# A change to a kernel

A Trainium2 kernel in raw Bass. Each change is traced through the code before it is run; then its result is given, and at the end why.

## The inputs

From the reference program:

~~~python
kernel_name = 'mk_cond_seq_d2_seqx_r4_3ef755'
~~~

The reference program's inputs, by name, type and shape:

~~~text
x: float32 [16, 256, 256]
itok_B_6_14: int32 [16]
itok_B_34_63: int32 [16]
fside_Bx16xSxS_0: float32 [16, 16, 256, 256]
mask_Bx1xSxS_bk0: bool [16, 1, 256, 256]
L0_cond_ln_g: float32 [256]
L0_cond_ln_b: float32 [256]
L0_cond_subj_emb: float32 [32, 64]
L0_cond_hyp_w1: float32 [64, 128]
L0_cond_hyp_b1: float32 [128]
L0_cond_hyp_w2: float32 [128, 128]
L0_cond_hyp_b2: float32 [128]
L0_cond_sty_w1: float32 [128, 64]
L0_cond_sty_b1: float32 [64]
L0_cond_sty_w2: float32 [64, 512]
L0_cond_sty_b2: float32 [512]
L0_cond_router_w: float32 [256, 8]
L0_cond_exp_w1: float32 [8, 256, 1024]
L0_cond_exp_b1: float32 [8, 1024]
L0_cond_exp_w2: float32 [8, 1024, 256]
L0_cond_exp_b2: float32 [8, 256]
L1_cond_W_ada: float32 [256, 512]
L1_cond_b_ada: float32 [512]
L1_cond_Wq: float32 [256, 256]
L1_cond_bq: float32 [256]
L1_cond_Wk: float32 [256, 256]
L1_cond_bk: float32 [256]
L1_cond_Wv: float32 [256, 256]
L1_cond_bv: float32 [256]
L1_cond_Wo: float32 [256, 256]
L1_cond_bo: float32 [256]
L1_cond_W1: float32 [256, 1024]
L1_cond_b1: float32 [1024]
L1_cond_W2: float32 [1024, 256]
L1_cond_b2: float32 [256]
L1_cond_g2: float32 [256]
L1_cond_beta2: float32 [256]
~~~

## The kernel

This version passes the check below. Parts that the changes do not touch are left out, as marked.

~~~python
from contextlib import ExitStack
import numpy as np
import concourse.bass as bass
from concourse import mybir
F32 = mybir.dt.float32
F32R = mybir.dt.float32r
I32 = mybir.dt.int32
U32 = mybir.dt.uint32
U8 = mybir.dt.uint8
ALU = mybir.AluOpType
ACT = mybir.ActivationFunctionType
X = mybir.AxisListType.X
P = 128
B, T, D = 16, 256, 256
J = T // P
C = D // P
E, FF = 8, 1024
F = FF // P
K = 2
H, HD = 16, 16
SUBJ, SE, SH = 32, 64, 128
REGION = B * T + P
TILES = (K * B * T - P) // P + E
# ... lines 24 to 28 left out
IDENT, BELOW, ONES, SLOT, TILE_NO, REGION_ROW, SPREAD, CONSTS = 0, 128, 256, 384, 392, 464, 472, 728
class Steps:
    def __init__(self, eng, sem, base=0):
        self.eng, self.sem, self.at = eng, sem, base
    def did(self, instruction):
        self.at = self.at + 1
        instruction.then_inc(self.sem, 1)
    def then(self, instruction):
        self.did(instruction)
        self.eng.wait_ge(self.sem, self.at)
    def then_alone(self, instruction):
        self.did(instruction)
        wait_alone(self.eng, self.sem, self.at)
def wait_alone(eng, sem, value):
    if isinstance(value, int):
        eng.wait_ge(sem, value)
    else:
        value = eng.to_reg(value)
        eng.wait_ge(sem, 1)
        eng.wait_ge(sem, value)
def wait_free(eng, sem, value, alone=False):
    if isinstance(value, int):
        if value > 0:
            eng.wait_ge(sem, value)
    elif alone:
        wait_alone(eng, sem, value)
    else:
        eng.wait_ge(sem, value)
def exists(n):
    return not isinstance(n, int) or 0 <= n < B
# ... lines 59 to 69 left out
def spread(ap, shape, at):
    return ap.unsqueeze(at).to_broadcast(shape)
def condition_and_route(nc, ctx, io, keep):
    sems = {}
    def sem(name):
        if name not in sems:
            sems[name] = ctx.enter_context(nc.semaphore(name))
        return sems[name]
    def sb(name, shape, dt=F32):
        return ctx.enter_context(nc.sbuf_tensor(name, shape, dt))
    def bank(name):
        return ctx.enter_context(nc.psum_tensor(name, [P, 512], F32))
# ... lines 82 to 85 left out
    slot8 = const[:, SLOT:SLOT + E]
    region_row = const[:, REGION_ROW:REGION_ROW + E]
    gates, out_row = keep["gates"], keep["out_row"]
# ... lines 89 to 92 left out
    xin = [sb(f"xin{i}", [P, J, D]) for i in range(2)]
    row_stats = sb("row_stats", [P, J, 6])
    row_mv = sb("row_mv", [P, J, 2])
    row_rstd = sb("row_rstd", [P, J])
    col_stats = sb("col_stats", [P, C, 6])
    col_mv = sb("col_mv", [P, C, 2])
    col_rstd = sb("col_rstd", [P, C])
    col_scale = sb("col_scale", [P, C])
    col_mean_s = sb("col_mean_s", [P, C])
    col_shift = sb("col_shift", [P, C])
    minus_half = sb("minus_half", [P, 2])
    gamma = sb("gamma", [P, C, B])
    beta = sb("beta", [P, C, B])
    columns = sb("columns", [P, 2, C * T])
    hT, h2T = [columns[:, i, :].rearrange("p (c t) -> p c t", c=C) for i in range(2)]
    token_rows = sb("token_rows", [P, 2, J * D])
    h2 = [token_rows[:, i, :].rearrange("p (j d) -> p j d", j=J) for i in range(2)]
    logits = sb("logits", [P, J, E])
    best = sb("best", [P, J, E])
    best_at = sb("best_at", [P, J, E], U32)
    gap = sb("gap", [P, J])
    gap_exp = sb("gap_exp", [P, J])
    gap_sum = sb("gap_sum", [P, J])
    chosen = sb("chosen", [P, K, J])
    onehot = sb("onehot", [P, K * J, E])
    picked = sb("picked", [P, J, E])
    count = sb("count", [P, E])
    rank_base = sb("rank_base", [P, J, E])
    count_mid = sb("count_mid", [P, E])
    rank_sel = sb("rank_sel", [P, K * J, E])
    row_f = sb("row_f", [P, K * J])
    row_i = [sb(f"row_i{i}", [P, K * J], U32) for i in range(2)]
    chosen_all = sb("chosen_all", [P, B, K * J])
    row_all = sb("row_all", [P, B, K * J])
# ... lines 127 to 135 left out
    htok = [xin[0][:, i, :] for i in range(2)]
    y = xin[1][:, 0, :]
# ... lines 138 to 149 left out
    ps_logit, ps_rank, ps_back = ps_th0, ps_th1, ps_y
# ... lines 151 to 156 left out
    def w1_piece(e, k):
        start = (k % C) * FF + (k // C) * 512
        return w1[:, bass.ds(e, 1), start:start + 512].rearrange("p e n -> p (e n)")
    def w2_piece(e, k):
        return w2[:, bass.ds(e, 1), k * 512:(k + 1) * 512].rearrange("p e n -> p (e n)")
    block = ctx.enter_context(nc.Block())
    @block.sync
    def _(sp):
        sp.dma_start(const[:], io["const"]).then_inc(consts_in, 16)
        sp.dma_start(vec[:], io["vec"]).then_inc(consts_in, 16)
        for i in range(2):
            sp.dma_start(xin[i][:], x_rows[i]).then_inc(sem(f"x_in{i}"), 16)
# ... lines 169 to 176 left out
        with sp.Fori(1, B // 2) as i:
            for par in range(2):
                wait_alone(sp, sem("xn_ready"), J * (2 * i + par - 1))
                sp.dma_start(xin[par][:], x_rows[bass.ds(2 * i + par, 1)].rearrange("b p j d -> p (b j) d")
                             ).then_inc(sem(f"x_in{par}"), 16)
        for par in range(2):
            sp.wait_ge(sem(f"row_sent{par}"), 16 * K * J * (B // 2))
        sp.wait_ge(sem("pad_sent"), 16 * E)
        sp.wait_ge(sem("tables_ready"), 1)
        def expert_of(t):
            return sp.value_load(tile_tab[0:1, 0, bass.ds(t, 1)], min_val=0, max_val=E - 1)
        def load(tile):
            wait_free(sp, sem("tile_turned"), tile.t - 1, alone=True)
            row = sp.value_load(tile_tab[0:1, 1, bass.ds(tile.t, 1)], min_val=0, max_val=E * REGION - P)
            sp.dma_start(htok[tile.par], dispatch[bass.ds(row, P), :]).then_inc(sem(f"tile_in{tile.par}"), 16)
        def load_b1(tile):
            wait_free(sp, sem("hid_ready"), 2 * (tile.t - 1), alone=True)
            row = io["b1"][bass.ds(expert_of(tile.t), 1), :].rearrange("e n -> (e n)")
            sp.dma_start(b1[tile.par][:], row.partition_broadcast(P)).then_inc(sem(f"b1_in{tile.par}"), 16)
        def load_b2(tile):
            wait_free(sp, sem("y_ready"), tile.t - 1, alone=True)
            row = io["b2"][bass.ds(expert_of(tile.t), 1), :].rearrange("e n -> (e n)")
            sp.dma_start(b2[tile.par][:], row.partition_broadcast(P)).then_inc(sem(f"b2_in{tile.par}"), 16)
        def store(t):
            sp.wait_ge(sem("y_ready"), t + 1)
            sp.dma_start(expert_out[bass.ds(t * P, P), :], y).then_inc(sem("y_sent"), 16)
# ... lines 203 to 215 left out
    def _(pool):
# ... lines 217 to 220 left out
        pool.indirect_dma_start(cond["emb"][0:B, :], None, io["subj_emb"],
                                bass.IndirectOffsetOnAxis(ap=cond["ids"][:, 0:1], axis=0),
                                bounds_check=SUBJ - 1, oob_is_err=False).then_inc(sem("emb_in"), 16)
        def row_rsqrt(b):
            pool.wait_ge(sem("row_var_ready"), b + 1)
            if not (isinstance(b, int) and b == 0):
                pool.wait_ge(sem("xn_ready"), J * b)
            pool.tensor_tensor(row_rstd[:], row_mv[:, :, 1], minus_half[:, 0:J], ALU.pow).then_inc(sem("row_rstd_ready"), 1)
        def col_rsqrt(b):
            pool.wait_ge(sem("col_var_ready"), b + 1)
            pool.tensor_tensor(col_rstd[:], col_mv[:, :, 1], minus_half[:, 0:C], ALU.pow).then_inc(sem("col_rstd_ready"), 1)
        def send_rows(b, par):
            wait_alone(pool, sem("row_i_ready"), b + 1)
            wait_alone(pool, sem("h2_ready"), b + 1)
            for k in range(K):
                for j in range(J):
                    q = k * J + j
                    pool.indirect_dma_start(dispatch, bass.IndirectOffsetOnAxis(ap=row_i[par][:, q:q + 1], axis=0),
                                            h2[par][:, j, :], None,
                                            bounds_check=E * REGION - 1, oob_is_err=False).then_inc(sem(f"row_sent{par}"), 16)
        def step(i, par, rows, cols, routed):
            b = 2 * i + par
            if rows:
                row_rsqrt(b)
            if cols:
                col_rsqrt(b - 1)
            if routed:
# ... lines 248 to 251 left out
        for e in range(E):
            pool.indirect_dma_start(dispatch, bass.IndirectOffsetOnAxis(ap=pad_i[:, e:e + 1], axis=0),
# ... lines 254 to 256 left out
        def body(tile):
            if a_tile(tile.t):
                e = pool.value_load(tile_tab[0:1, 0, bass.ds(tile.t, 1)], min_val=0, max_val=E - 1)
                for k in range(PARTS):
                    wait_alone(pool, sem("w2_upper"), PARTS * tile.t + k + 1)
                    pool.tensor_tensor(w2_part["lo"][:, k, :], w2_piece(e, k), w2_part["hi"][:, k, :].bitcast(F32),
                                       ALU.subtract).then_inc(sem("w2_split"), 1)
        tile_loop(pool, body)
    @block.scalar
    def _(act):
        cond_scalar(nc, act, cond, vec, sem)
        def load_experts(b):
            for dst, src in ((w1, io["w1"]), (w2, io["w2"])):
                dst, src = [ap.rearrange("p e (i n) -> p (e i) n", i=2)[:, bass.ds(b, 1), :] for ap in (dst[:], src)]
                act.dma_start(dst, src).then_inc(sem("w_in"), 16)
        def step(i, par, rows, cols, routed):
            b = 2 * i + par
            if rows:
                load_experts(b)
            if routed:
                act.wait_ge(sem("gap_ready"), b - 1)
                act.activation(gap_exp[:], gap[:], ACT.Exp).then_inc(sem("gap_exp_ready"), 1)
            if rows:
                act.wait_ge(sem("xnT_done"), b + 1)
                if not (isinstance(b, int) and b == 0):
                    act.wait_ge(sem("h2T_ready"), b)
                for c in range(C):
                    act.activation(hT[:, c, :], ps_t[:, c * T:(c + 1) * T], ACT.Identity, bias=vec[:, LN_B + c:LN_B + c + 1],
                                   scale=vec[:, LN_G + c:LN_G + c + 1]).then_inc(sem("hT_ready"), 1)
            if cols:
                p = 1 - par
                own = i if par else i - 1
                act.wait_ge(sem("back_done"), b)
                if not (isinstance(own, int) and own == 0):
                    act.wait_ge(sem(f"row_sent{p}"), 16 * K * J * own)
# ... lines 292 to 302 left out
        def upper_w1(t):
            e = act.value_load(tile_tab[0:1, 0, bass.ds(t, 1)], min_val=0, max_val=E - 1)
            for k in range(PARTS):
                wait_free(act, sem("w1_used"), PARTS * (t - 1) + k + 1, alone=True)
                act.activation(w1_part["hi"][:, k, :], w1_piece(e, k), ACT.Copy).then_inc(sem("w1_upper"), 1)
        def upper_w2(t):
            e = act.value_load(tile_tab[0:1, 0, bass.ds(t, 1)], min_val=0, max_val=E - 1)
            for k in range(PARTS):
                wait_free(act, sem("w2_used"), PARTS * (t - 1) + k + 1, alone=True)
# ... lines 312 to 325 left out
    def _(pe):
# ... lines 327 to 329 left out
        def step(i, par, rows, cols, routed):
            b = 2 * i + par
            if routed:
                pe.wait_ge(sem("picked_ready"), b - 1)
                pe.matmul(ps_rank[:, 0:J * E], below, picked[:].rearrange("p j e -> p (j e)"), start=True, stop=True)
                pe.matmul(ps_rank[:, J * E:2 * J * E], ones, picked[:].rearrange("p j e -> p (j e)"),
                          start=True, stop=True).then_inc(sem("rank_done"), 1)
            if rows:
                pe.wait_ge(sem("xn_ready"), J * (b + 1))
                if not (isinstance(b, int) and b == 0):
                    pe.wait_ge(sem("hT_ready"), C * b)
# ... lines 341 to 343 left out
                last.then_inc(sem("xnT_done"), 1)
            if cols:
                pe.wait_ge(sem("h2T_ready"), b)
                if not (isinstance(b, int) and b == 1):
                    pe.wait_ge(sem("logits_taken"), b - 1)
                for j in range(J):
                    for c in range(C):
                        last = pe.matmul(ps_logit[:, j * E:(j + 1) * E], h2T[:, c, j * P:(j + 1) * P], router[:, c, :],
                                         start=(c == 0), stop=(c == C - 1))
                last.then_inc(sem("logits_done"), 1)
                if not (isinstance(b, int) and b == 1):
                    pe.wait_ge(sem("h2_ready"), b - 1)
                for j in range(J):
                    for c in range(C):
                        last = pe.transpose(ps_back[:, j * D + c * P:j * D + (c + 1) * P], h2T[:, c, j * P:(j + 1) * P], ident)
                last.then_inc(sem("back_done"), 1)
        xin_n = keep["xn"]
        pipeline(pe, step)
        def turn_in(tile):
            t = tile.t
            pe.wait_ge(sem(f"tile_in{tile.par}"), 16 * (tile.before + 1))
            if isinstance(t, int) and t == 0:
                pe.wait_ge(sem("h2_ready"), B)
                pe.wait_ge(sem("hT_ready"), C * B)
            else:
                pe.wait_ge(sem("htokT_split"), t)
            for c in range(C):
                last = pe.transpose(ps_t[:, c * P:(c + 1) * P], htok[tile.par][:, c * P:(c + 1) * P], ident)
            last.then_inc(sem("tile_turned"), 1)
        def up(t):
            pe.wait_ge(sem("htokT_split"), t + 1)
            for k in range(PARTS):
                i, c = k // C, k % C
                pe.wait_ge(sem("w1_split"), PARTS * t + k + 1)
                if c == 0:
                    wait_free(pe, sem("hid_ready"), 2 * t + i - 1)
                for n, (a, b) in enumerate(PASSES):
                    last = pe.matmul(ps_h[i][:, :], htokT[a][:, c, :], w1_part[b][:, k, :],
                                     start=(c == 0 and n == 0), stop=(c == C - 1 and n == 2))
                last.then_inc(sem("w1_used"), 1)
        def turn_hidden(t):
            pe.wait_ge(sem("hid_ready"), 2 * (t + 1))
            wait_free(pe, sem("hidT_split"), 2 * t)
            for f in range(F):
                last = pe.transpose(ps_th[f // 4][:, (f % 4) * P:(f % 4 + 1) * P], hid[:, f * P:(f + 1) * P], ident)
            last.then_inc(sem("hid_turned"), 1)
        def down(t):
            pe.wait_ge(sem("hidT_split"), 2 * (t + 1))
            wait_free(pe, sem("y_ready"), t)
            for k in range(PARTS):
                pe.wait_ge(sem("w2_split"), PARTS * t + k + 1)
                for f in (2 * k, 2 * k + 1):
                    for n, (a, b) in enumerate(PASSES):
                        last = pe.matmul(ps_y[:, 0:D], hidT[a][:, f * P:(f + 1) * P], w2_part[b][:, k, (f % 2) * D:(f % 2 + 1) * D],
                                         start=(f == 0 and n == 0), stop=(f == F - 1 and n == 2))
                last.then_inc(sem("w2_used"), 1)
        def body(tile):
            t = tile.t
            if a_tile(t - 1):
                turn_hidden(t - 1)
            if a_tile(t):
                up(t)
            if a_tile(t + 1):
                turn_in(tile.ahead(1))
            if a_tile(t - 1):
                down(t - 1)
        tile_loop(pe, body)
    @block.vector
    def _(dve):
        xn = keep["xn"]
        dve.wait_ge(consts_in, consts_need)
# ... lines 415 to 512 stand in the diff
        s.then(dve.tensor_tensor(tiles_n[:], count[:], region_row, ALU.subtract))
        dve.tensor_copy(pad_i[:], pad_f[:]).then_inc(sem("pad_ready"), 1)
        s.then(dve.tensor_scalar(tiles_n[:], tiles_n[:], float(P - 1), 1.0 / P, ALU.add, ALU.mult))
        s.then(dve.tensor_scalar(tiles_n[:], tiles_n[:], -(P - 1) / (2.0 * P), MAGIC, ALU.add, ALU.add))
        s.then(dve.tensor_scalar(tiles_n[:], tiles_n[:], -MAGIC, None, ALU.add))
        s.then(dve.tensor_copy(tiles_cum[0][:], tiles_n[:]))
        now = 0
        for shift in (1, 2, 4):
            s.did(dve.tensor_copy(tiles_cum[1 - now][:, 0:shift], tiles_cum[now][:, 0:shift]))
            s.then(dve.tensor_tensor(tiles_cum[1 - now][:, shift:E], tiles_cum[now][:, shift:E], tiles_cum[now][:, 0:E - shift], ALU.add))
            now = 1 - now
        cum = tiles_cum[now]
        s.then(dve.tensor_tensor(delta[:], cum[:], tiles_n[:], ALU.subtract))
        s.then(dve.tensor_scalar(delta[:], delta[:], float(P), None, ALU.mult))
        s.then(dve.tensor_tensor(delta[:], delta[:], region_row, ALU.subtract))
        tile_no = const[0:1, TILE_NO:TILE_NO + TILES]
        s.then(dve.tensor_tensor(tiles, spread(tile_no, [1, TILES, E], 2), spread(cum[0:1, :], [1, TILES, E], 1), ALU.is_ge))
        s.then(dve.tensor_reduce(tile_e[:], tiles, X, ALU.add))
        s.then(dve.tensor_scalar(tile_e[:], tile_e[:], float(E - 1), None, ALU.min))
        s.then(dve.tensor_tensor(tiles, spread(tile_e[:], [1, TILES, E], 2), spread(slot8[0:1, :], [1, TILES, E], 1), ALU.is_equal))
        s.then(dve.tensor_tensor(tiles, tiles, spread(delta[0:1, :], [1, TILES, E], 1), ALU.mult))
        s.did(dve.tensor_reduce(tile_row[:], tiles, X, ALU.add))
        s.then(dve.tensor_scalar(tile_ok[:], tile_no, cum[0:1, E - 1:E], None, ALU.is_lt))
        s.then(dve.scalar_tensor_tensor(tile_row[:], tile_no, float(P), tile_row[:], ALU.mult, ALU.subtract))
        s.then(dve.tensor_tensor(tile_row[:], tile_row[:], tile_ok[:], ALU.mult))
        s.did(dve.tensor_copy(tile_tab[:, 0, :], tile_e[:]))
        dve.tensor_copy(tile_tab[:, 1, :], tile_row[:]).then_inc(sem("tables_ready"), 1)
        dve.wait_ge(sem("h2T_ready"), B)
        every = chosen_all[:].rearrange("p b q -> p (b q)")
        s.then(dve.tensor_tensor(big, spread(every, [P, B * K * J, E], 2), spread(slot8, [P, B * K * J, E], 1), ALU.is_equal))
        s.then(dve.tensor_tensor(big, big, spread(delta[:], [P, B * K * J, E], 1), ALU.mult))
        s.then(dve.tensor_reduce(every, big, X, ALU.add))
        s.then(dve.tensor_tensor(every, every, row_all[:].rearrange("p b q -> p (b q)"), ALU.add))
        s.did(dve.tensor_copy(out_row[:], chosen_all[:]))
        dve.wait_ge(sem("w_in"), 16 * 2 * B)
        dve.wait_ge(sem("tables_ready"), 1)
        def lower_hidden(t):
            for i in range(2):
                dve.wait_ge(sem("hidT_upper"), 2 * t + i + 1)
                cols = slice(i * 512, (i + 1) * 512)
                dve.scalar_tensor_tensor(hidT["lo"][:, cols], ps_th[i][:, :], 0.0, hidT["hi"][:, cols].bitcast(F32),
                                         ALU.max, ALU.subtract).then_inc(sem("hidT_split"), 1)
        def take_hidden(tile, i):
            t = tile.t
            dve.wait_ge(sem("w1_used"), PARTS * t + C * (i + 1))
            if i == 0:
# ... lines 559 to 562 left out
        def lower_w1(t, e, k):
            wait_alone(dve, sem("w1_upper"), PARTS * t + k + 1)
            dve.tensor_tensor(w1_part["lo"][:, k, :], w1_piece(e, k), w1_part["hi"][:, k, :].bitcast(F32),
                              ALU.subtract).then_inc(sem("w1_split"), 1)
        def lower_tokens(t):
            dve.wait_ge(sem("htokT_upper"), t + 1)
            dve.tensor_tensor(htokT["lo"][:], ps_t[:, 0:C * P].rearrange("p (c m) -> p c m", c=C), htokT["hi"][:].bitcast(F32),
                              ALU.subtract).then_inc(sem("htokT_split"), 1)
# ... lines 571 to 576 left out
        def body(tile):
            t = tile.t
            if a_tile(t + 1):
                e = dve.value_load(tile_tab[0:1, 0, bass.ds(t + 1, 1)], min_val=0, max_val=E - 1)
# ... lines 581 to 603 left out
        self.par = offset % 2
        self.before = UNROLL // 2 * round_ + offset // 2
    def ahead(self, n):
        return Tile(self.round, self.offset + n)
def a_tile(t):
    return not isinstance(t, int) or 0 <= t < TILES
# ... lines 610 to 653 left out
        last = pe.matmul(ps_a[:, m * B:(m + 1) * B], w["sty_w2"][:, m * P:(m + 1) * P], w["a3"][:, :], start=True, stop=True)
# ... lines 655 to 661 left out
def cond_scalar(nc, act, w, vec, sem):
# ... lines 663 to 669 left out
    act.activation(w["half"][:], w["turns"][:], ACT.Tanh, scale=0.5).then_inc(sem("tanh_ready"), 1)
def cond_vector(nc, dve, w, vec, ps_a, ps_b, gamma, beta, keep, sem):
    s = Steps(dve, sem("cond_step"))
    dve.wait_ge(sem("cond_in"), 16 * 6)
    s.then(dve.tensor_copy(w["t"][:], w["t_int"][:]))
    s.then(dve.tensor_scalar(w["q"][:], w["t"][:], 0.01, None, ALU.mult))
    s.then(dve.tensor_scalar(w["qh"][:], w["q"][:], 4097.0, None, ALU.mult))
    s.then(dve.tensor_tensor(w["r"][:], w["qh"][:], w["q"][:], ALU.subtract))
    s.then(dve.tensor_tensor(w["qh"][:], w["qh"][:], w["r"][:], ALU.subtract))
    s.then(dve.tensor_tensor(w["ql"][:], w["q"][:], w["qh"][:], ALU.subtract))
    s.then(dve.scalar_tensor_tensor(w["r"][:], w["qh"][:], -100.0, w["t"][:], ALU.mult, ALU.add))
    s.then(dve.scalar_tensor_tensor(w["r"][:], w["ql"][:], -100.0, w["r"][:], ALU.mult, ALU.add))
    s.then(dve.scalar_tensor_tensor(w["q"][:], w["r"][:], 0.01, w["q"][:], ALU.mult, ALU.add))
    s.then(dve.tensor_scalar(w["q"][:], w["q"][:], 4000.0, None, ALU.mult))
    for i in range(2):
        last = dve.tensor_scalar(w["angle"][:, i, :], w["q"][:], vec[:, FREQ:FREQ + 1], None, ALU.mult)
    s.then(last)
    for i in range(2):
        last = dve.tensor_scalar(w["turns"][:, i, :], w["angle"][:, i, :], 1.0 / (2 * np.pi), 0.25 * i, ALU.mult, ALU.add)
# ... lines 689 to 691 left out
    for part in two_pi:
        s.then(dve.scalar_tensor_tensor(w["angle"][:], w["turns"][:], -part, w["angle"][:], ALU.mult, ALU.add))
# ... lines 694 to 704 left out
    for c in range(C):
        dve.tensor_scalar(w["pre"][:, c, :], ps_a[:, c * B:(c + 1) * B], vec[:, STY_B2 + c:STY_B2 + c + 1], None, ALU.add)
        last = dve.tensor_scalar(beta[:, c, :], ps_a[:, (C + c) * B:(C + c + 1) * B], vec[:, STY_B2 + C + c:STY_B2 + C + c + 1], None, ALU.add)
    s.then(last)
    s.then(dve.tensor_scalar(w["neg"][:], w["pre"][:], -1.0, None, ALU.mult))
    dve.tensor_tensor(w["low"][:], w["pre"][:], w["neg"][:], ALU.min).then_inc(sem("low_ready"), 1)
    dve.wait_ge(sem("soft_log_ready"), 1)
    s.then(dve.scalar_tensor_tensor(gamma[:], w["pre"][:], 0.0, w["log"][:], ALU.max, ALU.add))
    s.then(dve.tensor_scalar(gamma[:], gamma[:], 1e-8, None, ALU.add))
    dve.wait_ge(sem("tanh_ready"), 1)
    s.then(dve.tensor_scalar(w["half"][:], w["half"][:], 1.0, 0.5, ALU.add, ALU.mult))
    dve.tensor_tensor(w["wave"][:], w["half"][:], w["turns"][:], ALU.mult).then_inc(sem("wave_ready"), 1)
    dve.wait_ge(sem("cond_product"), 6)
    for c in range(C):
        dve.tensor_scalar(keep["scale"][:, c, :], ps_b[:, c * B:(c + 1) * B], vec[:, ADA_B + c:ADA_B + c + 1], 1.0, ALU.add, ALU.add)
        last = dve.tensor_scalar(keep["shift"][:, c, :], ps_b[:, (C + c) * B:(C + c + 1) * B],
                                 vec[:, ADA_B + C + c:ADA_B + C + c + 1], None, ALU.add)
# ... lines 722 to 727 left out
def transformer(nc, ctx, io, keep):
    sems = {}
    def sem(name):
        if name not in sems:
            sems[name] = ctx.enter_context(nc.semaphore(name))
        return sems[name]
    def sb(name, shape, dt=F32):
        return ctx.enter_context(nc.sbuf_tensor(name, shape, dt))
    def bank(name):
        return ctx.enter_context(nc.psum_tensor(name, [P, 512], F32))
    const, vec, gates, out_row = keep["const"], keep["vec"], keep["gates"], keep["out_row"]
    scale, shift, xn = keep["scale"], keep["shift"], keep["xn"]
# ... lines 740 to 751 left out
    row_now = sb("row_now", [P, K * J], U32)
    gate_now = sb("gate_now", [P, K * J])
    mod_now = sb("mod_now", [P, 2, C])
    x = sb("x", [P, J, D])
    picked_rows = sb("picked_rows", [P, K * J, D])
# ... lines 757 to 781 left out
    hT = h_rows[:]
# ... lines 783 to 797 left out
    def _(sp):
        def load_x(n):
            wait_free(sp, sem("src_read"), n, alone=True)
            sp.dma_start(x[:], x_rows[bass.ds(n, 1)].rearrange("b p j d -> p (b j) d")).then_inc(sem("x2_in"), 16)
        def load_mask(n):
            wait_free(sp, sem("mask_taken"), n, alone=True)
            sp.dma_start(mask[:], mask_rows[bass.ds(n, 1)].rearrange("b p j k -> p (b j) k")).then_inc(sem("mask_in"), 16)
        def load_bias(n, c):
            wait_free(sp, sem("neg_ready"), J * (H * n + CHUNK * (c - RING + 1)), alone=True)
            sp.dma_start(bias[:, c % RING, :, :].rearrange("p h (j k) -> p h j k", j=J),
                         bias_rows[bass.ds(n, 1), :, c * CHUNK:(c + 1) * CHUNK].rearrange("b p h j k -> p (b h) j k")
                         ).then_inc(sem(f"bias_in{c % RING}"), 16)
        def send_parts(n):
            wait_free(sp, sem("stack_in"), 16 * 16 * n, alone=True)
# ... lines 812 to 816 left out
        def bring_stacks(n, par):
# ... lines 818 to 820 left out
            for which, dst, order in (("q", q_stack[par], ("hi", "lo", "hi", "lo")), ("k", k_stack[par], ("hi", "hi", "lo", "lo"))):
                for term, piece in enumerate(order):
                    rows = io[f"{which}_{piece}"].rearrange("(s i d) t -> i d s t", i=2, d=HD)
                    for i in range(2):
                        at = i * 64 + term * HD
                        sp.dma_start(dst[at:at + HD, :, :], rows[i]).then_inc(sem("stack_in"), 16)
        def step(n, par):
            starting = isinstance(n, int) and n < 0
# ... lines 829 to 833 left out
            if exists(n - 2):
                sp.wait_ge(sem("result_ready"), n - 1)
                sp.dma_start(out_rows[bass.ds(n - 2, 1)].rearrange("b p j d -> p (b j) d"), result[:]).then_inc(sem("out_sent"), 16)
# ... lines 837 to 854 left out
    def _(pool):
# ... lines 856 to 860 left out
        def gather(n):
            wait_free(pool, sem("src_read"), n)
            wait_free(pool, sem("xmT_ready"), C * n)
            pool.tensor_copy(gate_now[:], gates[:, bass.ds(n, 1), :, :].rearrange("p b k j -> p (b k j)")).then_inc(sem("entry_cols"), 1)
            pool.tensor_copy(mod_now[:, 0, :], scale[:, :, bass.ds(n, 1)].rearrange("p c b -> p (c b)")).then_inc(sem("entry_cols"), 1)
            pool.tensor_copy(mod_now[:, 1, :], shift[:, :, bass.ds(n, 1)].rearrange("p c b -> p (c b)")).then_inc(sem("entry_cols"), 1)
            pool.tensor_copy(row_now[:], out_row[:, bass.ds(n, 1), :].rearrange("p b q -> p (b q)")).then_inc(sem("entry_cols"), 1)
            wait_alone(pool, sem("entry_cols"), 4 * (n + 1))
            for q in range(K * J):
                pool.indirect_dma_start(picked_rows[:, q, :], None, io["expert_out"],
                                        bass.IndirectOffsetOnAxis(ap=row_now[:, q:q + 1], axis=0),
                                        bounds_check=TILES * P - 1, oob_is_err=False).then_inc(sem("rows_in"), 16)
        def add_mask(n, c):
            wait_alone(pool, sem(f"bias_in{c % RING}"), 16 * (2 * n + c // RING + 1))
            pool.wait_ge(sem("mask_taken"), n + 1)
            pool.tensor_tensor(bias[:, c % RING, :, :], bias[:, c % RING, :, :],
                               spread(mask_f[:].rearrange("p j k -> p (j k)"), [P, CHUNK, J * T], 1), ALU.add
                               ).then_inc(sem("bias_masked"), 1)
        def lower_gelu(n, pair):
            wait_alone(pool, sem("act_upper"), 4 * n + pair + 1)
            at = 2 * pair % 4
            pool.tensor_tensor(act_part["lo"][:, 2 * pair:2 * pair + 2, :], up_f[:, at:at + 2, :],
                               act_part["hi"][:, 2 * pair:2 * pair + 2, :].bitcast(F32), ALU.subtract).then_inc(sem("act_split"), 1)
        def take_mask(n):
            wait_alone(pool, sem("mask_in"), 16 * (n + 1))
            wait_free(pool, sem("bias_masked"), PIECES * n, alone=True)
            pool.tensor_scalar(mask_f[:], mask[:].bitcast(U8), MASKED, None, ALU.mult).then_inc(sem("mask_taken"), 1)
        def step(n, par):
            starting = isinstance(n, int) and n < 0
# ... lines 890 to 922 left out
    def _(act):
        for dst, name in ((wq, "wq"), (wk, "wk"), (wv, "wv")):
            act.dma_start(dst[:], io[name]).then_inc(sem("qkv_in"), 16)
        act.dma_start(bv[:], io["rows"][0].partition_broadcast(P)).then_inc(sem("qkv_in"), 16)
        act.wait_ge(sem("rows_in"), 16 * K * J)
        for i, dst in enumerate((bo, b2)):
            act.dma_start(dst[:], io["rows"][1 + i].partition_broadcast(P)).then_inc(sem("layer_in"), 16)
# ... lines 930 to 934 left out
        def exponentials(n, h, par):
            act.wait_ge(sem("neg_ready"), J * (H * n + h + 1))
            wait_free(act, sem("p_turned"), H * n + h - 1)
            for j in range(J):
                act.activation(prob[h % 2][:, j, :], neg[h % 2][:, j, :], ACT.Exp, scale=-1.0,
# ... lines 940 to 944 left out
        def modulate(n, par):
# ... lines 946 to 948 left out
            for c in range(C):
                act.activation(xmT[par][:, c, :], ps_g[1][:, c * T:(c + 1) * T], ACT.Identity, bias=mod_now[:, 1, c:c + 1],
                               scale=mod_now[:, 0, c:c + 1]).then_inc(sem("xmT_ready"), 1)
# ... lines 952 to 961 left out
        def take_hT(n):
            act.wait_ge(sem("h_turned"), n + 1)
            wait_free(act, sem("hT_split"), n)
            for c in range(C):
                act.activation(hT[:, c, :], ps_g[1][:, c * T:(c + 1) * T], ACT.Identity, bias=vec[:, LN2_B + c:LN2_B + c + 1],
                               scale=vec[:, LN2_G + c:LN2_G + c + 1]).then_inc(sem("hT2_ready"), 1)
        def tanh(n, pair):
            act.wait_ge(sem("ff1_done"), 4 * n + pair + 1)
            wait_free(act, sem("gelu_ready"), 4 * n + pair - 1)
            for i in range(2):
                f = 2 * pair + i
                act.activation(tanh_f[:, f % 4, :], ps_g[1 - pair % 2][:, i * T:(i + 1) * T], ACT.Tanh, bias=tanh_b[:, f:f + 1],
                               scale=0.851).then_inc(sem("tanh2_ready"), 1)
        def upper_gelu(n, pair):
            act.wait_ge(sem("gelu_ready"), 4 * n + pair + 1)
            wait_free(act, sem("ff2_done"), n)
            at = 2 * pair % 4
            act.activation(act_part["hi"][:, 2 * pair:2 * pair + 2, :], up_f[:, at:at + 2, :], ACT.Copy).then_inc(sem("act_upper"), 1)
        def step(n, par):
            for h in range(H):
# ... lines 982 to 990 left out
                if isinstance(n, int) and n == 0 and h == 8:
# ... lines 992 to 1009 left out
    def _(pe):
        def scores(n, h, par):
            if h == 0:
                wait_alone(pe, sem("stack_in"), 256 * (n + 1))
            wait_free(pe, sem("neg_ready"), J * (H * n + h - 1), alone=True)
            rows = slice((h % 2) * 64, (h % 2) * 64 + 64)
            for j in range(J):
                last = pe.matmul(ps_s[h % 2][:, j * T:(j + 1) * T], q_stack[par][rows, h // 2, j * P:(j + 1) * P].bitcast(F32R),
                                 k_stack[par][rows, h // 2, :].bitcast(F32R), start=True, stop=True)
# ... lines 1019 to 1050 left out
        def spread_inv(n):
            wait_alone(pe, sem("invT_ready"), n + 1)
            wait_free(pe, sem("result_ready"), n, alone=True)
# ... lines 1054 to 1057 left out
        def turn_x(n):
            pe.wait_ge(sem("xn2_ready"), J * (n + 1))
            wait_free(pe, sem("invT_ready"), n - 1)
            for c in range(C):
                for j in range(J):
                    last = pe.transpose(ps_g[1][:, c * T + j * P:c * T + (j + 1) * P], xn[:, j, c * P:(c + 1) * P], ident)
# ... lines 1064 to 1123 left out
        def step(n, par):
            for h in range(H):
# ... lines 1126 to 1130 left out
                if isinstance(n, int) and n == 1 and h == 0:
# ... lines 1132 to 1161 left out
    def _(dve):
        def chain(name, count, n):
            return Steps(dve, sem(name), count * n)
        def combine_first(n):
            wait_free(dve, sem("xn2_ready"), J * n)
            dve.wait_ge(sem("x2_in"), 16 * (n + 1))
            dve.wait_ge(sem("rows_in"), 16 * K * J * (n + 1))
            dve.wait_ge(sem("entry_cols"), 4 * (n + 1))
            for j in range(J):
                last = dve.scalar_tensor_tensor(src[:, j, :], picked_rows[:, j, :], gate_now[:, j:j + 1], x[:, j, :], ALU.mult, ALU.add)
# ... lines 1172 to 1188 left out
        def normalise(n):
            dve.wait_ge(sem("rstd_ready"), n + 1)
            for j in range(J):
                dve.tensor_scalar(xn[:, j, :], src[:, j, :], mv[:, j, 0:1], rstd[:, j:j + 1],
                                  ALU.subtract, ALU.mult).then_inc(sem("xn2_ready"), 1)
        def minimum(n, h, par):
# ... lines 1195 to 1197 left out
            wait_free(dve, sem("p_ready"), J * (H * n + h - 1), alone=True)
# ... lines 1199 to 1217 left out
        def scale_ctx(n):
# ... lines 1219 to 1221 left out
            dve.tensor_tensor(ctxT[:], ctx_raw[:], halves(ps_g[0][:, :]), ALU.mult).then_inc(sem("ctxT_ready"), 1)
        def lower(n, which, g, shift_by):
            dve.wait_ge(sem(f"{which}_split"), C * (2 * n + 1))
            for m in range(C):
                dve.scalar_tensor_tensor(part[f"{which}_lo"][:, m, :], ps_g[g][:, m * T:(m + 1) * T], shift_by[:, m:m + 1],
                                         part[f"{which}_hi"][:, m, :].bitcast(F32), ALU.add, ALU.subtract).then_inc(sem(f"{which}_split"), 1)
# ... lines 1228 to 1235 left out
        def residual(n):
            dve.wait_ge(sem("wo_done"), n + 1)
            wait_free(dve, sem("h_rows_ready"), J * n)
            dve.tensor_tensor(x3[:], halves(ps_g[0][:, :]), spread(bo[:], [P, J, D], 1), ALU.add).then_inc(sem("x3_ready"), 1)
        def moments(n):
# ... lines 1241 to 1245 left out
            wait_free(dve, sem("rstd2_ready"), n, alone=True)
# ... lines 1247 to 1250 left out
        def prepare_sum(n):
            wait_free(dve, sem("out_sent"), 16 * n)
            dve.tensor_tensor(x3b[:], x3[:], spread(b2[:], [P, J, D], 1), ALU.add).then_inc(sem("x3b_ready"), 1)
        def normalise2(n):
            dve.wait_ge(sem("rstd2_ready"), n + 1)
            wait_free(dve, sem("hT_split"), n)
            for j in range(J):
                dve.tensor_scalar(h_rows[:, j, :], x3[:, j, :], mv2[:, j, 0:1], rstd2[:, j:j + 1],
                                  ALU.subtract, ALU.mult).then_inc(sem("h_rows_ready"), 1)
        def split_hT(n):
            dve.wait_ge(sem("hT2_ready"), C * (n + 1))
            wait_free(dve, sem("ff1_done"), 4 * n)
            dve.tensor_copy(hT_part["hi"][:], hT).then_inc(sem("hT_upper"), 1)
            dve.wait_ge(sem("hT_upper"), n + 1)
            dve.tensor_tensor(hT_part["lo"][:], hT, hT_part["hi"][:].bitcast(F32), ALU.subtract).then_inc(sem("hT_split"), 1)
        def gelu(n, pair):
# ... lines 1267 to 1273 left out
            at = 2 * pair % 4
            dve.scalar_tensor_tensor(up_f[:, at:at + 2, :], tanh_f[:, at:at + 2, :], 1.0, up_f[:, at:at + 2, :],
                                     ALU.add, ALU.mult).then_inc(sem("gelu_ready"), 1)
# ... lines 1277 to 1280 left out
        def prepare_attention():
# ... lines 1282 to 1284 left out
            dve.tensor_scalar(tanh_b[:], vec[:, FF_B1:FF_B1 + F], 0.851, None, ALU.mult).then_inc(sem("setup_done"), 1)
        def prepare_rest():
# ... lines 1287 to 1289 left out
            for i in range(4):
                dve.tensor_scalar(w2["hi"][:, 2 * i:2 * i + 2, :].rearrange("p f d -> p (f d)"), w2_raw[i], 0.5, None,
                                  ALU.mult).then_inc(sem("w_upper"), 1)
# ... lines 1293 to 1356 left out
def layers(nc, io):
    with ExitStack() as ctx:
        keep = {
            "const": ctx.enter_context(nc.sbuf_tensor("const", [P, CONSTS], F32)),
            "vec": ctx.enter_context(nc.sbuf_tensor("vec", [P, VECS], F32)),
            "gates": ctx.enter_context(nc.sbuf_tensor("gates", [P, B, K, J], F32)),
            "out_row": ctx.enter_context(nc.sbuf_tensor("out_row", [P, B, K * J], U32)),
            "scale": ctx.enter_context(nc.sbuf_tensor("scale", [P, C, B], F32)),
            "shift": ctx.enter_context(nc.sbuf_tensor("shift", [P, C, B], F32)),
            "xn": ctx.enter_context(nc.sbuf_tensor("xn", [P, J, D], F32)),
            "consts_in": ctx.enter_context(nc.semaphore("consts_in")),
        }
        io["dispatch"] = nc.dram_tensor("dispatch", (E * REGION, D), F32, kind="Internal").ap()
        io["expert_out"] = nc.dram_tensor("expert_out", (TILES * P, D), F32, kind="Internal").ap()
        for name in ("q_hi", "q_lo", "k_hi", "k_lo"):
            io[name] = nc.dram_tensor(name + "_rows", (D, T), F32, kind="Internal").ap()
# ... lines 1373 to 1376 left out
def kernel(**inputs):
# ... lines 1378 to 1380 left out
    def first(name):
        return given["L0_cond_" + name]
    def second(name):
# ... lines 1384 to 1419 left out
    io = {k: nc.dram_tensor(k + "_dram", v.shape, mybir.dt.from_np(v.dtype), kind="ExternalInput").ap() for k, v in arrays.items()}
    io["out"] = nc.dram_tensor("out_dram", (B * T, D), F32, kind="ExternalOutput").ap()
# ... lines 1422 to 1424 left out
~~~

## The check

Each version is built for the chip and then run in the instruction-level simulator with its race detector on. The run must end, and the outputs must be finite and agree with the reference within bounds. A version can fail by a data race, a semaphore race, a deadlock, NaN or inf, wrong values, a read of memory that it has not written, or a refusal by the build. The simulator fills memory that was never written with NaN and refuses most reads of bytes that still belong to an earlier tile.

## Change 1, to the kernel above

~~~diff
--- before.py
+++ after.py
@@ -415,98 +415,118 @@
         cond_vector(nc, dve, cond, vec, ps_h0, ps_h1, gamma, beta, keep, sem)
         dve.tensor_copy(count[:], region_row).then_inc(sem("count_ready"), 1)
         dve.wait_ge(sem("count_ready"), 1)
-        def row_moments(b, i, par):
-            dve.wait_ge(sem(f"x_in{par}"), 16 * (i + 1))
-            for j in range(J):
-                last = dve.bn_stats(row_stats[:, j, :], xin[par][:, j, :])
-            last.then_inc(sem("row_stats_done"), 1)
-            wait_free(dve, sem("row_rstd_ready"), b, alone=True)
-            wait_alone(dve, sem("row_stats_done"), b + 1)
-            for j in range(J):
-                last = dve.bn_aggr(row_mv[:, j, :], row_stats[:, j, :])
-            last.then_inc(sem("row_mv_done"), 1)
-            dve.wait_ge(sem("row_mv_done"), b + 1)
-            dve.tensor_scalar(row_mv[:, :, 1], row_mv[:, :, 1], 1e-5, None, ALU.add).then_inc(sem("row_var_ready"), 1)
-        def normalise_rows(b, par):
-            dve.wait_ge(sem("row_rstd_ready"), b + 1)
-            if not (isinstance(b, int) and b == 0):
-                dve.wait_ge(sem("xnT_done"), b)
-            for j in range(J):
-                dve.tensor_scalar(xn[:, j, :], xin[par][:, j, :], row_mv[:, j, 0:1], row_rstd[:, j:j + 1],
-                                  ALU.subtract, ALU.mult).then_inc(sem("xn_ready"), 1)
-        def column_moments(b):
-            dve.wait_ge(sem("hT_ready"), C * (b + 1))
-            for c in range(C):
-                last = dve.bn_stats(col_stats[:, c, :], hT[:, c, :])
-            last.then_inc(sem("col_stats_done"), 1)
-            wait_alone(dve, sem("col_stats_done"), b + 1)
-            for c in range(C):
-                last = dve.bn_aggr(col_mv[:, c, :], col_stats[:, c, :])
-            last.then_inc(sem("col_mv_done"), 1)
-            dve.wait_ge(sem("col_mv_done"), b + 1)
-            dve.tensor_scalar(col_mv[:, :, 1], col_mv[:, :, 1], 1e-8, None, ALU.add).then_inc(sem("col_var_ready"), 1)
-        def modulate_columns(b):
-            dve.wait_ge(sem("col_rstd_ready"), b + 1)
-            s = Steps(dve, sem("col_step"), 3 * b)
-            s.then(dve.tensor_tensor(col_scale[:], col_rstd[:], gamma[:, :, bass.ds(b, 1)].rearrange("p c b -> p (c b)"), ALU.mult))
-            s.then(dve.tensor_tensor(col_mean_s[:], col_mv[:, :, 0], col_scale[:], ALU.mult))
-            s.then(dve.tensor_tensor(col_shift[:], beta[:, :, bass.ds(b, 1)].rearrange("p c b -> p (c b)"), col_mean_s[:], ALU.subtract))
-            if not (isinstance(b, int) and b == 0):
-                dve.wait_ge(sem("back_done"), b)
-            for c in range(C):
-                last = dve.tensor_scalar(h2T[:, c, :], hT[:, c, :], col_scale[:, c:c + 1], col_shift[:, c:c + 1], ALU.mult, ALU.add)
-            last.then_inc(sem("h2T_ready"), 1)
-        ROUTE_STEPS = 16
-        def route(b, own, par):
-            s = Steps(dve, sem("route_step"), ROUTE_STEPS * b)
-            dve.wait_ge(sem("logits_done"), b + 1)
-            dve.tensor_copy(logits[:], ps_logit[:, 0:J * E].rearrange("p (j e) -> p j e", j=J)).then_inc(sem("logits_taken"), 1)
-            wait_alone(dve, sem("logits_taken"), b + 1)
-            for j in range(J):
-                last = dve.max(best[:, j, :], logits[:, j, :])
-            s.then_alone(last)
-            for j in range(J):
-                last = dve.max_index(best_at[:, j, :], best[:, j, :], logits[:, j, :])
-            s.did(last)
-            dve.tensor_tensor(gap[:], best[:, :, 1], best[:, :, 0], ALU.subtract).then_inc(sem("gap_ready"), 1)
-            dve.wait_ge(sem("route_step"), s.at)
-            s.then(dve.tensor_copy(chosen[:], best_at[:, :, 0:K].rearrange("p j k -> p k j")))
-            choice = chosen[:].rearrange("p k j -> p (k j)")
-            s.then(dve.tensor_tensor(onehot[:], spread(choice, [P, K * J, E], 2), spread(slot8, [P, K * J, E], 1), ALU.is_equal))
-            dve.tensor_tensor(picked[:], onehot[:, 0:J, :], onehot[:, J:2 * J, :], ALU.add).then_inc(sem("picked_ready"), 1)
-            s.did(dve.tensor_copy(chosen_all[:, bass.ds(b, 1), :].rearrange("p b q -> p (b q)"), choice))
-            dve.wait_ge(sem("gap_exp_ready"), b + 1)
-            s.then(dve.tensor_scalar(gap_sum[:], gap_exp[:], 1.0, None, ALU.add))
-            first = gates[:, bass.ds(b, 1), 0, :].rearrange("p b j -> p (b j)")
-            second = gates[:, bass.ds(b, 1), 1, :].rearrange("p b j -> p (b j)")
-            s.then(dve.reciprocal(gap_sum[:], gap_sum[:]))
-            s.did(dve.tensor_tensor(second, gap_exp[:], gap_sum[:], ALU.mult))
-            s.did(dve.tensor_copy(first, gap_sum[:]))
-            dve.wait_ge(sem("rank_done"), b + 1)
-            n = J * E
-            s.did(dve.tensor_tensor(rank_base[:, 0, :], ps_rank[:, 0:E], count[:], ALU.add))
-            s.then(dve.tensor_tensor(count_mid[:], ps_rank[:, n:n + E], count[:], ALU.add))
-            s.did(dve.tensor_tensor(rank_base[:, 1, :], ps_rank[:, E:2 * E], count_mid[:], ALU.add))
-            s.then(dve.tensor_tensor(count[:], ps_rank[:, n + E:n + 2 * E], count_mid[:], ALU.add))
-            s.then(dve.tensor_tensor(rank_sel[:].rearrange("p (k j) e -> p k j e", k=K), onehot[:].rearrange("p (k j) e -> p k j e", k=K),
-                                     spread(rank_base[:], [P, K, J, E], 1), ALU.mult))
-            s.then(dve.tensor_reduce(row_f[:], rank_sel[:], X, ALU.add))
-            s.did(dve.tensor_copy(row_all[:, bass.ds(b, 1), :].rearrange("p b q -> p (b q)"), row_f[:]))
-            if not (isinstance(own, int) and own == 0):
-                dve.wait_ge(sem(f"row_sent{par}"), 16 * K * J * own)
-            dve.tensor_copy(row_i[par][:], row_f[:]).then_inc(sem("row_i_ready"), 1)
+        ROUTE_STEPS = 13
         def step(i, par, rows, cols, routed):
             b = 2 * i + par
+            n = J * E
+            route = Steps(dve, sem("route_step"), ROUTE_STEPS * (b - 2))
+            scale = Steps(dve, sem("col_step"), 3 * (b - 1))
+            choice = chosen[:].rearrange("p k j -> p (k j)")
+            if cols:
+                dve.wait_ge(sem("hT_ready"), C * b)
+                for c in range(C):
+                    last = dve.bn_stats(col_stats[:, c, :], hT[:, c, :])
+                last.then_inc(sem("col_stats_done"), 1)
+            if routed:
+                dve.wait_ge(sem("logits_done"), b - 1)
+                dve.tensor_copy(logits[:], ps_logit[:, 0:n].rearrange("p (j e) -> p j e", j=J)).then_inc(sem("logits_taken"), 1)
+            if cols:
+                wait_alone(dve, sem("col_stats_done"), b)
+                for c in range(C):
+                    last = dve.bn_aggr(col_mv[:, c, :], col_stats[:, c, :])
+                last.then_inc(sem("col_mv_done"), 1)
+            if routed:
+                wait_alone(dve, sem("logits_taken"), b - 1)
+                for j in range(J):
+                    last = dve.max(best[:, j, :], logits[:, j, :])
+                route.did(last)
+            if cols:
+                dve.wait_ge(sem("col_mv_done"), b)
+                dve.tensor_scalar(col_mv[:, :, 1], col_mv[:, :, 1], 1e-8, None, ALU.add).then_inc(sem("col_var_ready"), 1)
+            if routed:
+                wait_alone(dve, sem("route_step"), route.at)
+                for j in range(J):
+                    last = dve.max_index(best_at[:, j, :], best[:, j, :], logits[:, j, :])
+                route.did(last)
+                dve.tensor_tensor(gap[:], best[:, :, 1], best[:, :, 0], ALU.subtract).then_inc(sem("gap_ready"), 1)
             if rows:
-                row_moments(b, i, par)
+                dve.wait_ge(sem(f"x_in{par}"), 16 * (i + 1))
+                dve.bn_stats(row_stats[:, 0, :], xin[par][:, 0, :])
+            if routed:
+                dve.wait_ge(sem("route_step"), route.at)
+                route.did(dve.tensor_copy(chosen[:], best_at[:, :, 0:K].rearrange("p j k -> p k j")))
+            if rows:
+                dve.bn_stats(row_stats[:, 1, :], xin[par][:, 1, :]).then_inc(sem("row_stats_done"), 1)
+            if routed:
+                dve.wait_ge(sem("route_step"), route.at)
+                route.did(dve.tensor_tensor(onehot[:], spread(choice, [P, K * J, E], 2), spread(slot8, [P, K * J, E], 1), ALU.is_equal))
+            if rows:
+                wait_free(dve, sem("row_rstd_ready"), b, alone=True)
+                wait_alone(dve, sem("row_stats_done"), b + 1)
+                for j in range(J):
+                    last = dve.bn_aggr(row_mv[:, j, :], row_stats[:, j, :])
+                last.then_inc(sem("row_mv_done"), 1)
+            if routed:
+                dve.wait_ge(sem("route_step"), route.at)
+                dve.tensor_tensor(picked[:], onehot[:, 0:J, :], onehot[:, J:2 * J, :], ALU.add).then_inc(sem("picked_ready"), 1)
+            if rows:
+                dve.wait_ge(sem("row_mv_done"), b + 1)
+                dve.tensor_scalar(row_mv[:, :, 1], row_mv[:, :, 1], 1e-5, None, ALU.add).then_inc(sem("row_var_ready"), 1)
             if cols:
-                column_moments(b - 1)
+                dve.wait_ge(sem("col_rstd_ready"), b)
+                scale.did(dve.tensor_tensor(col_scale[:], col_rstd[:], gamma[:, :, bass.ds(b - 1, 1)].rearrange("p c b -> p (c b)"), ALU.mult))
             if routed:
-                route(b - 2, i - 1, par)
+                route.did(dve.tensor_copy(chosen_all[:, bass.ds(b - 2, 1), :].rearrange("p b q -> p (b q)"), choice))
+                dve.wait_ge(sem("gap_exp_ready"), b - 1)
+                route.did(dve.tensor_scalar(gap_sum[:], gap_exp[:], 1.0, None, ALU.add))
+            if cols:
+                dve.wait_ge(sem("col_step"), scale.at)
+                scale.did(dve.tensor_tensor(col_mean_s[:], col_mv[:, :, 0], col_scale[:], ALU.mult))
+            if routed:
+                dve.wait_ge(sem("route_step"), route.at)
+                route.did(dve.reciprocal(gap_sum[:], gap_sum[:]))
+                summed = route.at
+                dve.wait_ge(sem("rank_done"), b - 1)
+                route.did(dve.tensor_tensor(rank_base[:, 0, :], ps_rank[:, 0:E], count[:], ALU.add))
+                route.did(dve.tensor_tensor(count_mid[:], ps_rank[:, n:n + E], count[:], ALU.add))
+            if cols:
+                dve.wait_ge(sem("col_step"), scale.at)
+                scale.did(dve.tensor_tensor(col_shift[:], beta[:, :, bass.ds(b - 1, 1)].rearrange("p c b -> p (c b)"), col_mean_s[:], ALU.subtract))
+            if routed:
+                dve.wait_ge(sem("route_step"), summed)
+                first = gates[:, bass.ds(b - 2, 1), 0, :].rearrange("p b j -> p (b j)")
+                second = gates[:, bass.ds(b - 2, 1), 1, :].rearrange("p b j -> p (b j)")
+                dve.tensor_tensor(second, gap_exp[:], gap_sum[:], ALU.mult).then_inc(sem("gates_ready"), 1)
+                dve.wait_ge(sem("route_step"), route.at)
+                route.did(dve.tensor_tensor(rank_base[:, 1, :], ps_rank[:, E:2 * E], count_mid[:], ALU.add))
+                dve.tensor_tensor(count[:], ps_rank[:, n + E:n + 2 * E], count_mid[:], ALU.add).then_inc(sem("count_ready"), 1)
+            if cols:
+                dve.wait_ge(sem("col_step"), scale.at)
+                wait_free(dve, sem("back_done"), b - 1)
+                for c in range(C):
+                    last = dve.tensor_scalar(h2T[:, c, :], hT[:, c, :], col_scale[:, c:c + 1], col_shift[:, c:c + 1], ALU.mult, ALU.add)
+                last.then_inc(sem("h2T_ready"), 1)
+            if routed:
+                dve.wait_ge(sem("route_step"), route.at)
+                route.did(dve.tensor_tensor(rank_sel[:].rearrange("p (k j) e -> p k j e", k=K), onehot[:].rearrange("p (k j) e -> p k j e", k=K),
+                                            spread(rank_base[:], [P, K, J, E], 1), ALU.mult))
+                dve.tensor_copy(first, gap_sum[:]).then_inc(sem("gates_ready"), 1)
             if rows:
-                normalise_rows(b, par)
-            if cols:
-                modulate_columns(b - 1)
+                dve.wait_ge(sem("row_rstd_ready"), b + 1)
+                wait_free(dve, sem("xnT_done"), b)
+                dve.tensor_scalar(xn[:, 0, :], xin[par][:, 0, :], row_mv[:, 0, 0:1], row_rstd[:, 0:1],
+                                  ALU.subtract, ALU.mult).then_inc(sem("xn_ready"), 1)
+            if routed:
+                dve.wait_ge(sem("route_step"), route.at)
+                route.did(dve.tensor_reduce(row_f[:], rank_sel[:], X, ALU.add))
+            if rows:
+                dve.tensor_scalar(xn[:, 1, :], xin[par][:, 1, :], row_mv[:, 1, 0:1], row_rstd[:, 1:2],
+                                  ALU.subtract, ALU.mult).then_inc(sem("xn_ready"), 1)
+            if routed:
+                dve.wait_ge(sem("route_step"), route.at)
+                wait_free(dve, sem(f"row_sent{par}"), 16 * K * J * (i - 1))
+                dve.tensor_copy(row_i[par][:], row_f[:]).then_inc(sem("row_i_ready"), 1)
+                route.did(dve.tensor_copy(row_all[:, bass.ds(b - 2, 1), :].rearrange("p b q -> p (b q)"), row_f[:]))
         pipeline(dve, step)
         s = Steps(dve, sem("table_step"))
         s.did(dve.tensor_scalar(pad_f[:], count[:], vec[:, PART:PART + 1], None, ALU.add))
~~~

### Trace

1. The diff has one hunk, in the vector block.
- `row_moments`, `normalise_rows`, `column_moments`, `modulate_columns` and `route` go; their instructions are interleaved in `step`.
- `ROUTE_STEPS` goes from 16 to 13; bases become `ROUTE_STEPS * (b - 2)` and `3 * (b - 1)`.
- The two gate writes leave `route_step` for a new semaphore `gates_ready`; the write of `count` moves to `count_ready`.
- `row_all` is written after `row_i[par]`. Column statistics come before row statistics, and `h2T` before `xn`.
- Buffers, among others: `row_stats`, `row_mv`, `col_*`, `hT`, `h2T`, `xn`, `logits`, `best`, `chosen`, `onehot`, `picked`, `rank_*`, `count`, `gates`. PSUM: `ps_logit`, `ps_rank`. No storage is added.

2. Does 13 match? The `route.did` calls in order: max 1, max_index 2, chosen 3, onehot 4, chosen_all 5, gap_sum 6, reciprocal 7, rank_base[0] 8, count_mid 9, rank_base[1] 10, rank_sel 11, row_f 12, row_all 13. At b=2 the base is 0 and it ends at 13; at b=3 the base is 13; at b=9 the base is 91; at b=17 the base is 195 and the end 208. `scale.did` occurs three times: b=1 base 0, b=16 base 45. Negative bases at b=0 and b=1 belong to branches not taken. The counts agree.

3. Routing dependences by number.
- `logits` has `wait_alone(dve, sem("logits_taken"), b - 1)` before `max`.
- `max_index` waits 1; `chosen` waits `route.at` = 2; `onehot` waits 3; `picked` waits 4.
- `gap` reads `best`, covered by the wait for 1.
- `reciprocal` waits 6, so `gap_sum` is written. `summed = route.at` is 7, and the gate product waits for it. The later `first` copy is behind the same wait.
- `rank_base[1]` and `count` wait 9; `rank_sel` waits 10; `row_f` waits 11; `row_i` waits 12, and `row_all` follows that wait.
Every in-step read has a wait at or beyond its producer.

4. Is `count` raced? It now increments `count_ready`, and the only wait on that is the initial `dve.wait_ge(sem("count_ready"), 1)`. The next step reads it in `rank_base[:, 0, :]`. The Trainium skill's VectorE page warns that its DRAIN does not make a same-engine read-after-write safe; a semaphore does. After `count`, `rank_sel` is issued and incremented to 11, and the engine then waits for 11 before `row_f`. The PSUM page states that the VectorE queue is strict FIFO, and existing code covers unsignalled predecessors through a later one's increment, as with `last.then_inc(sem("col_stats_done"), 1)`. When 11 arrives, the earlier `count` has finished. This holds at b=17 too, before `pad_f` reads `count`. The early wait for 1 is met only by the initial copy, since later increments come behind it in the same stream. The question closes on the wait before `tensor_reduce(row_f...)`.

5. Do the gate writes lose protection? The product reads `gap_exp`, which ACT overwrites after the next `gap_ready`. The product precedes the wait for 9, `rank_sel` and the wait for 11, so it is finished before the next `gap`. `first` reads `gap_sum` before `row_f`; the wait for 12 covers it before the next step rewrites `gap_sum`. No wait on `gates_ready` is printed. The gates are consumed in the later `transformer` function.

6. Column path. `dve.wait_ge(sem("hT_ready"), C * b)` precedes `bn_stats`; at b=1 it needs 2, at b=16 it needs 32. `bn_aggr` waits `col_stats_done` b, epsilon waits `col_mv_done` b, and Pool signals `col_rstd_ready` b. Then `col_scale`, `col_mean_s`, `col_shift` and `h2T` wait 1, 2 and 3 above the base. Overwriting `col_mv` is safe against Pool's previous read because the previous step waited for `col_rstd_ready`. `wait_free(dve, sem("back_done"), b - 1)` skips at b=1 and asks 1 at b=2, protecting `h2T` from PE's reads; the logits matmuls precede the back transposes on PE.

7. Row path. `bn_stats` for j=0 has no increment and j=1 signals `row_stats_done`. The wait for b+1 thus covers both, again through FIFO. `row_mv` is rewritten after `wait_free(dve, sem("row_rstd_ready"), b, alone=True)`, so Pool's previous read is done. `xn[:, 0]` waits `row_rstd_ready` b+1 and `xnT_done` b; `xn[:, 1]` follows those same waits. Pool may rewrite `row_rstd` only at `xn_ready` J*(b+1), two per row block: 2 after b=0, 4 after b=1, 32 after b=15. SP reloads `xin[par]` at J*(b-1), after every read for b-2.

8. Can the new order deadlock? Steady state, b=4:
- DVE waits `hT_ready` 8; ACT gives this in its step 3 from `xnT_done` 4 and `h2T_ready` 3, both fed by DVE step 3.
- `logits_done` 3 comes from PE step 3 after `h2T_ready` 3 and `logits_taken` 2.
- DVE emits `col_var_ready` 4, `gap_ready` 3, `picked_ready` 3 and `row_var_ready` 5 before waiting for `col_rstd_ready` 4. Pool takes row then column, so both its inputs exist.
- `gap_exp_ready` 3: ACT starts step 4 with `gap_ready` 3, before needing `xnT_done` 5. Its step 3 tail needs `back_done` 3 and rows sent two blocks earlier, available from step 3 and before.
- `rank_done` 3: PE starts step 4 with `picked_ready` 3, before `xn_ready` 10. Its step 3 tail needs `h2_ready` 2, from ACT step 2.
- `h2T` needs `back_done` 3, from PE step 3. Then `xn` releases PE and ACT.
No cycle.

9. Ends of the pipeline. The body of `pipeline` is left out; the guards and totals imply rows for b 0 to 15, columns 1 to 16, routing 2 to 17. At b=16 rows is false and Pool's `row_rsqrt` is also skipped, so `col_rsqrt` still runs. At b=17 only routing runs; `rank_done` 16 needs `picked_ready` 16, both present. `row_sent` asks 64*(i-1): zero at i=1 and skipped, 448 at i=8, matching seven earlier sends of that parity.

10. PSUM. `ps_logit, ps_rank, ps_back = ps_th0, ps_th1, ps_y` are separate tensors. DVE reads `ps_logit` between `logits_done` and `logits_taken`, and PE waits for the latter. DVE reads `ps_rank` after `rank_done` b-1; PE's next write waits for `picked_ready` b, which comes after those reads and the waits behind them. No collision appears.

11. Tail reads. `row_all` is now the last unwaited write. `every` reads it much later, after many `s.then` waits on later DVE instructions in the same FIFO, so it has landed. `row_i` is released only after Pool's earlier sends through `row_sent`.

12. Legality. Every instruction form and shape is retained; `gates_ready` adds one semaphore, and the total cannot be formed from the printed lines. Register waits before `bn_aggr`, `max` and `max_index` still use `wait_alone`. All operands start at partition 0, so the two-input quadrant hang does not apply.

13. No printed dependence is left open and no wait cycle appears. The riskiest access is the next step's read of `count` without a direct `count_ready` wait; `dve.wait_ge(sem("route_step"), route.at)` before the row reduction closes it. The forecast is a pass; the remaining doubt is semaphore or register limits in the unseen builder.

Verdict before the run: it passes the check (chance of passing: 86 in 100).

### Result

The version passed the check.

## Why change 1 passed

A near version deadlocked:

~~~text
DeadlockException: Deadlock detected!
simulate(): machine quiescent with 21 timeline(s) still parked — deadlock:
  core 0 I-12534: parked on SemWait { wait: SyncWait { sync_type: semaphore, id: 106, ant_name: Some("xn_ready"), wait_mode: sem_ge_reg, wait_value: None, wait_reg: Some("SP_tmp_82") }, receive_overhead_ns: 0 }
  core 0 I-1462: parked on SemWait { wait: SyncWait { sync_type: semaphore, id: 144, ant_name: Some("gap_ready"), wait_mode: sem_ge_imm, wait_value: Some(2), wait_reg: None }, receive_overhead_ns: 8 }
[cut]
~~~

From that version to this one:

~~~diff
--- before.py
+++ after.py
@@ -416,5 +416,5 @@
         dve.tensor_copy(count[:], region_row).then_inc(sem("count_ready"), 1)
         dve.wait_ge(sem("count_ready"), 1)
-        ROUTE_STEPS = 15
+        ROUTE_STEPS = 13
         def step(i, par, rows, cols, routed):
             b = 2 * i + par
~~~

The change could most easily have broken at `ROUTE_STEPS`. `Steps` starts from `ROUTE_STEPS * (b - 2)`, a count that must equal what earlier steps really added to `route_step`. The printed `step` makes 13 `route.did` calls; the two gate writes moved to `gates_ready` and the last `count` write to `count_ready`. With `ROUTE_STEPS = 13`, b=3 starts at 13 and each wait is met by its own producer. The rule comes from the code.

The near version had 15. At b=2 the base is 0, so that step runs and leaves 13. At b=3 the base is 15: `max` raises the semaphore to 14, but `wait_alone(dve, sem("route_step"), route.at)` asks 16. The vector queue stops before `max_index` and `gap`, so `gap_ready` stays at 1. The message shows a wait on `gap_ready` for 2, which fits ACT's `act.wait_ge(sem("gap_ready"), b - 1)` at b=3. `xn` for b=3 is never written, so `xn_ready` stays at 6; the parked SP wait is likely the reload for b=5, which needs 8. These are effects; the printed part does not name the `route_step` wait.

The order inside each step also holds: the later `rank_sel` increment, awaited before `row_f`, covers `count`.

On a chip. No chip run of this version is shown, and a pass in the simulator leaves that open.

The trace in hindsight. The forecast was right. Step 2 decided it: thirteen increments counted by name, with bases 0, 13, 91 and 195 and an end of 208, exactly the count the near version got wrong. Step 8 found no cycle in the steady state.

Step 6 is false in one listing: "`col_scale`, `col_mean_s`, `col_shift` and `h2T` wait 1, 2 and 3 above the base". `col_scale` waits on `col_rstd_ready`; only the other three wait 1, 2 and 3.

Step 9 inferred the guards of the left-out `pipeline`, and step 8 took `h2_ready` from left-out ACT lines. The pass settles the doubt about semaphore or register limits in the build.

To carry over. When instructions are moved off a counted semaphore, recount the increments per step and compare them with the constant that forms the next step's base. A constant too large passes the first step and stalls the second.
